# A change to a kernel

A Trainium2 kernel in raw Bass. Each change is traced through the code before it is run; then its result is given, and at the end why.

## The inputs

From the reference program:

~~~python
kernel_name = 'mk_audio_tower_d1_tok_audfeat512_r4_913191'
~~~

The reference program's inputs, by name, type and shape:

~~~text
x: float32 [16, 32, 750]
L0_tok_W_ve: float32 [128, 32]
L0_tok_b_ve: float32 [128]
L0_tok_W_lin: float32 [128, 128]
L0_tok_b_lin: float32 [128]
L0_attn_wq: float32 [128, 128]
L0_attn_bq: float32 [128]
L0_attn_wk: float32 [128, 128]
L0_attn_bk: float32 [128]
L0_attn_wv: float32 [128, 128]
L0_attn_bv: float32 [128]
L0_attn_wg: float32 [128, 128]
L0_attn_bg: float32 [128]
L0_ffn_Wr: float32 [128, 8]
L0_ffn_W1: float32 [8, 128, 512]
L0_ffn_b1: float32 [8, 512]
L0_ffn_W2: float32 [8, 512, 128]
L0_ffn_b2: float32 [8, 128]
~~~

## The kernel

This version passes the check below. Parts that the changes do not touch are left out, as marked.

~~~python
from contextlib import ExitStack
import numpy as np
import concourse.bass as bass
from concourse import mybir
F32 = mybir.dt.float32
BF16 = mybir.dt.bfloat16
I32 = mybir.dt.int32
U32 = mybir.dt.uint32
ALU = mybir.AluOpType
ACT = mybir.ActivationFunctionType
AX_X = mybir.AxisListType.X
B, CH, T, D = 16, 32, 750, 128
H, DH = 8, 16
C = 125
NC = T // C
HALF = NC // 2
N = B * T
E, F, CAP = 8, 512, 1024
# ... lines 19 to 35 left out
        self.no, self.pair, self.slot = no, pair, slot
# ... lines 37 to 42 left out
PER_BLOCK = B // BLOCKS
BATCH = 2
GROUPS = (0, 1), (1, 2), (2, 4), (4, 6), (6, 8)
# ... lines 46 to 52 left out
def unit_order():
    order = [("n0", 0), ("n1", 0), ("w", 0), ("r0", 0), ("r1", 0)]
    for n in range(-1, B + 1):
        own, after, before = 0 <= n < B, n + 1 < B, n >= 1
# ... lines 57 to 82 left out
AT = {u: k for k, u in enumerate(ORDER)}
# ... lines 84 to 90 left out
def constants(lin_T=None, ve=None, lin_bias=None, router=None, projections=None):
# ... lines 92 to 97 left out
    parts = {
# ... lines 99 to 106 left out
        "ident": np.eye(128),
        "projections": laid(projections, 4 * D),
        "ones": np.ones((128, 128)),
# ... lines 110 to 117 left out
        "k_of": np.broadcast_to(np.arange(1, 4)[None, :], (128, 3)),
        "same_twice": 2.0 * (p[:, None] % E == p[None, :] % E),
        "sign_base": np.broadcast_to(np.array([0, T - DVE_PART, T])[None, :], (128, 3)),
# ... lines 121 to 128 left out
        "numbers": np.broadcast_to(np.concatenate([
            np.repeat(np.arange(128), RUN), np.repeat(np.arange(G), RUN),
            (np.arange(B)[None, :] * NC + np.arange(NC)[:, None]).reshape(-1)])[None, :],
            (128, (128 + G) * RUN + TILES)),
    }
    at = 0
# ... lines 135 to 140 left out
def program(nc, x, w1, b1, w2, b2, consts, bias_row, out):
# ... lines 142 to 147 left out
    with ExitStack() as ctx:
# ... lines 149 to 157 left out
        ones16 = sb("ones16", [C, C], BF16)
        def const(name, rows=128):
            at, n = CONSTS[name]
            return cst[0:rows, at:at + n]
        ident = const("ident")
        logits = sb("logits", [C, NC, B * E])
# ... lines 164 to 204 left out
        bank = p1("bank", [128, BANKS, 512])
# ... lines 206 to 249 left out
        def all_steps(step):
            for n in range(-1, B + 2):
                own = n if 0 <= n < B else None
                after = n + 1 if n + 1 < B else None
                before = n - 1 if 1 <= n <= B else None
# ... lines 255 to 257 left out
        def _(sp):
            sp.dma_start(cst[:, 0:FIRST], consts[:, 0:FIRST]).then_inc(embedding_in, 16)
            ident_at = CONSTS["ident"][0]
# ... lines 261 to 265 left out
            def load(it):
                j, lo, slot = it // PER_BLOCK, it % PER_BLOCK * CH, it % PER_BLOCK
                mine = slice(lo, lo + CH)
# ... lines 269 to 273 left out
                for at in (0, 64):
                    sp.dma_start(r_in[slot][at:at + CH, :], smooth[mine, j, :]).then_inc(r_loaded[slot], 16)
# ... lines 276 to 280 left out
                for at in (0, 64):
                    sp.dma_start(e_in[slot][at:at + CH, :], s_norm[j % 2][mine, :]).then_inc(e_loaded[slot], 16)
                    sp.dma_start(e_in[slot][at + CH:at + CH + 1, :],
                                 rstd_rows[j % 2][lo:lo + 1, :]).then_inc(e_loaded[slot], 16)
            load(0)
            def step(n, own, after, before, last):
                if n + 2 < B:
# ... lines 288 to 300 left out
        def _(pe):
            pe.wait_ge(embedding_in, 16 * 2)
            pe.matmul(bank[:, 1, 0:CH + 1], const("lin_T"), const("ve"), start=True, stop=True)
            pe.matmul(bank[:, 2, 0:E], const("centre"), const("router"), start=True, stop=True).then_inc(setup_pe, 1)
            pe.wait_ge(setup_act, 1)
            pe.matmul(bank[:, 3, 0:CH + 1], const("centre"), we_d[:, :], start=True, stop=True).then_inc(setup_pe, 1)
            pe.wait_ge(setup_act, 2)
            centred = wec_d[:, 0:CH].unsqueeze(1).broadcast_to([D, PER_BLOCK, CH])
            for g in range(PER_BLOCK):
                rows = slice(g * CH, (g + 1) * CH)
                pe.matmul(bank[rows, 0, 0:128], wec_d[:, 0:CH], centred, start=True, stop=True, skip_group_check=True)
                pe.matmul(bank[rows, 0, 128:129], wec_d[:, 0:CH], wec_d[:, CH:CH + 1], start=True, stop=True,
                          skip_group_check=True)
            pe.matmul(bank[0:C, 2, 0:1], wec_d[:, CH:CH + 1].broadcast_to([D, C]), wec_d[:, CH:CH + 1],
# ... lines 315 to 318 left out
            def projection_weights():
                pe.wait_ge(consts_in, 16 * 3)
                for at in (0, 64):
                    m = pe.matmul(ps_score[at:at + CH + 1, 1, :], wec_d[:, :], const("projections"), start=True, stop=True)
                m.then_inc(setup_pe, 1)
            def keep_warm(n):
                for k in range(n):
                    pe.matmul(ps_score[:, 3, :], const("centre"), const("projections"), start=True, stop=True)
# ... lines 327 to 335 left out
            def scores(it, b):
# ... lines 337 to 342 left out
                for t in range(BATCH):
                    mine = chunk(first_of(b) + t)
                    for g in range(4):
                        rows = slice(32 * g, 32 * g + 32)
                        m = pe.matmul(ps_score[0:C, g, t * 2 * C:(t + 1) * 2 * C], k_feat[it % 2][rows, mine],
                                      q_pair[it % 2][rows, :, mine], start=True, stop=True, skip_group_check=True)
                m.then_inc(scored, 1)
            def values(it, b):
# ... lines 351 to 355 left out
                for t in range(BATCH):
# ... lines 357 to 359 left out
                    for g in range(4):
                        rows = slice(32 * g, 32 * g + 32)
                        pe.matmul(out[rows, t * C:(t + 1) * C], state[it % 2][rows, :, NC - 2 - c],
                                  q[it % 2][rows, chunk(c)], start=not begun, stop=False, skip_group_check=True)
# ... lines 364 to 366 left out
                for t in range(BATCH):
                    for e in range(2):
                        for g in range(4):
                            rows = slice(32 * g, 32 * g + 32)
                            m = pe.matmul(out[rows, t * C:(t + 1) * C],
# ... lines 372 to 383 left out
            def variance_unit(j):
                pe.wait_ge(read["n1"], j + 1)
                ps = claim("w", j)
                for c in range(NC):
                    m = pe.matmul(ps[0:C, c * PER_BLOCK:(c + 1) * PER_BLOCK], prod[:, chunk(c)], const("block_mean"),
                                  start=True, stop=True)
                m.then_inc(filled["w"], 1)
            def spread_units(j):
                pe.wait_ge(rstd_spread, j + 1)
                for k in range(2):
                    ps = claim(f"r{k}", j)
                    for c in range(HALF):
                        m = pe.transpose(ps[:, chunk(c)],
                                         rstd_wide[:, k * HALF + c, :, :].rearrange("p b c -> p (b c)"), ident[0:C, 0:C])
# ... lines 398 to 408 left out
            def gate_units(it):
                slot = it % PER_BLOCK
                pe.wait_ge(e_loaded[slot], (it // PER_BLOCK + 1) * 64)
                for k, at in enumerate((0, 64)):
                    pe.matmul(claim(f"g{k}", it)[:, 0:HALF * C], w_raw[at:at + CH + 2, 3, :],
                              e_in[slot][at:at + CH + 2, half_of(k)], start=True, stop=True).then_inc(filled[f"g{k}"], 1)
            def token_units(it):
                ps = [claim(f"u{k}", it) for k in range(2)]
                for t in range(2):
                    for k, at in enumerate((0, 64)):
# ... lines 419 to 437 left out
            def output_units(it):
# ... lines 439 to 441 left out
                for c in range(HALF):
                    for k, at in enumerate((0, 64)):
# ... lines 444 to 495 left out
        def _(act):
# ... lines 497 to 501 left out
            act.activation(we_d[:, CH:CH + 1], bank[:, 1, CH:CH + 1], ACT.Identity, bias=const("lin_bias"))
            act.copy(o_rhs[:, D:D + E], bank[:, 2, 0:E]).then_inc(setup_act, 1)
            act.wait_ge(setup_pe, 2)
            act.copy(wec_d[:, :], bank[:, 3, 0:CH + 1]).then_inc(setup_act, 1)
# ... lines 506 to 508 left out
            act.activation(b_eps[:, :], bank[0:C, 2, 0:1], ACT.Identity, bias=const("eps", C),
                           scale=1.0 / D).then_inc(setup_act, 1)
            act.wait_ge(setup_pe, 4)
            act.copy(h_w[0:CH + 1, :], ps_score[0:CH + 1, 0, 0:D + E])
            act.copy(h_w[64:64 + CH + 1, :], ps_score[64:64 + CH + 1, 0, 0:D + E])
            act.wait_ge(setup_pe, 5)
            for at in (0, 64):
                i = act.copy(w_raw[at:at + CH + 1, :, :].rearrange("p k d -> p (k d)"), ps_score[at:at + CH + 1, 1, :])
            i.then_inc(setup_act, 1)
            def features(it, k):
# ... lines 519 to 522 left out
                for e in range(2):
                    act.activation(q_pair[it % 2][:, e, half_of(k)], src, ACT.Copy, scale=const("parity")[:, e:e + 1])
                act.copy(q[it % 2][:, half_of(k)], src).then_inc(read[f"q{k}"], 1)
                act.wait_ge(filled[f"k{k}"], it + 1)
                act.copy(k_feat[it % 2][:, half_of(k)], bank_of(f"k{k}", it)[:, 0:HALF * C]).then_inc(read[f"k{k}"], 1)
            def copy_scores(it, b):
# ... lines 529 to 532 left out
                act.copy(prob[no % 2][:, 2:4, :, :, :].rearrange("p g t e i -> p g (t e i)"),
                         ps_score[0:C, 2:4, 0:BATCH * 2 * C]).then_inc(high_copied, 1)
            def rows(it, k):
# ... lines 536 to 540 left out
                act.copy(row_sb[slot][:, k * HALF:(k + 1) * HALF, 0:D + E],
# ... lines 542 to 550 left out
            def values_out(it, k):
# ... lines 552 to 560 left out
                for e in range(2):
                    i = act.copy(dst[:, :, e, :, e, :], src[:, :, 4:8, e, :])
                i.then_inc(read[f"u{k}"], 1)
            def keep_rstd(j):
# ... lines 565 to 567 left out
                for k in range(2):
                    act.wait_ge(normed, 2 * j + k + 1)
                    act.copy(rstd_rows[j % 2][:, half_of(k)], bank_of(f"r{k}", j)[:, 0:HALF * C]
                             ).then_inc(read[f"r{k}"], 1)
            def keep_logits(it):
                act.wait_ge(row_done, it + 1)
                act.copy(logits[:, :, it * E:(it + 1) * E], row_sb[it % ROW_BUFFERS][:, :, D:D + E]).then_inc(logits_kept, 1)
            keep_rstd(0)
            def step(n, own, after, before, last):
# ... lines 577 to 592 left out
                if before is not None:
                    rows(before, 0)
                    rows(before, 1)
# ... lines 596 to 599 left out
        def _(pool):
# ... lines 601 to 611 left out
            def mask_high(it, b):
# ... lines 613 to 617 left out
                pool.tensor_tensor(high, high, const("mask", C).rearrange("p (g i) -> p g i", g=4)[:, 2:4, :].unsqueeze(2)
                                   .broadcast_to([C, 2, BATCH, 2 * C]), ALU.mult).then_inc(high_masked, 1)
            def first_rstd(j, pieces=range(3)):
# ... lines 621 to 625 left out
                for k in pieces:
                    pool.tensor_tensor(rstd_tok[:, k * n:(k + 1) * n, :].rearrange("p c b -> p (c b)"),
                                       var_tok[:, k * n:(k + 1) * n, :].rearrange("p c b -> p (c b)"),
                                       const("half", C)[:, 0:n * PER_BLOCK], ALU.pow).then_inc(rstd1_done, 1)
            def second_rstd(it):
# ... lines 631 to 633 left out
                pool.tensor_tensor(row_sb[it % ROW_BUFFERS][:, :, RSTD_AT], moments2[:, :, 1], const("half", C)[:, 0:NC],
                                   ALU.pow).then_inc(rstd2_done, 1)
            def decay_gate(it):
                pool.wait_ge(read["g1"], it + 1)
                g = gate[it % 2][:, :].rearrange("p (c i) -> p c i", i=C)
                pool.tensor_tensor(g, g, const("gate_decay").unsqueeze(1).broadcast_to([D, NC, C]),
# ... lines 640 to 662 left out
        def _(dve):
# ... lines 664 to 700 left out
            def spread_rstd(j):
# ... lines 702 to 704 left out
                dve.tensor_copy(rstd_wide[:, :, :, :].rearrange("p c b s -> p (c b) s"),
                                rstd_tok[:, :, :].rearrange("p c b -> p (c b)").unsqueeze(2)
                                .broadcast_to([C, NC * PER_BLOCK, CH])).then_inc(rstd_spread, 1)
# ... lines 708 to 715 left out
            def mask_low(it, b):
# ... lines 717 to 720 left out
                dve.tensor_tensor(prob[no % 2][:, 0:2, :, :, :].rearrange("p g t e i -> p g t (e i)"),
                                  ps_score[0:C, 0:2, 0:BATCH * 2 * C].rearrange("p g (t i) -> p g t i", t=BATCH),
                                  const("mask", C).rearrange("p (g i) -> p g i", g=4)[:, 0:2, :].unsqueeze(2)
                                  .broadcast_to([C, 2, BATCH, 2 * C]), ALU.mult).then_inc(low_masked, 1)
            def gated_out(it, b):
# ... lines 726 to 731 left out
                mine = slice(first_of(b) * C, (first_of(b) + BATCH) * C)
                dve.tensor_tensor(attn[it % 2][:, mine], bank_of(f"a{b}", it)[:, 0:BATCH * C], gate[it % 2][:, mine],
                                  ALU.mult).then_inc(gated, 1)
            def states(it):
# ... lines 736 to 738 left out
                dve.tensor_tensor(products[:, :, :],
                                  bank_of("s", it)[:, 0:(NC - 1) * 32].rearrange("p (m v) -> p v m", v=32),
                                  const("pair_decay").unsqueeze(2).broadcast_to([D, 32, NC - 1]),
# ... lines 742 to 745 left out
                dve.tensor_tensor_scan(state[it % 2][:, :, :].rearrange("p v m -> p (v m)"), const("state_decay"),
                                       products[:, :, :].rearrange("p v m -> p (v m)"), 0.0, ALU.mult,
                                       ALU.add).then_inc(state_done, 1)
            def keys(it, k):
# ... lines 750 to 753 left out
                dve.tensor_tensor(k_tok[:, first:first + 2, :],
                                  bank_of(f"u{k}", it)[0:C, :].rearrange("p (t d) -> p t d", t=2)[:, :, 0:D],
                                  const("k_decay", C).unsqueeze(1).broadcast_to([C, 2, D]),
# ... lines 757 to 772 left out
            def finish_rows(it):
# ... lines 774 to 777 left out
                dve.tensor_tensor(row[:, :, D:D + E], row[:, :, D:D + E],
                                  row[:, :, RSTD_AT].unsqueeze(2).broadcast_to([C, NC, E]), ALU.mult
# ... lines 780 to 785 left out
            dve.tensor_tensor(a_blk[:, :], bank[:, 0, 0:128], const("same_item"), ALU.mult).then_inc(squares_set, 1)
# ... lines 787 to 794 left out
            def step(n, own, after, before, last):
                normed_now = NORM_AT.get(n)
                j = SMOOTH_AT.get(n)
                if n == 0:
                    dve.tensor_copy(numbers16[:, :], const("numbers"))
                    dve.tensor_copy(tri16[:, :], const("rank_tri", C))
                    dve.tensor_copy(ones16[:, :], const("ones", C)[:, 0:C])
# ... lines 802 to 847 left out
        scratch_act = s2("scratch_act", [128, T])
# ... lines 849 to 865 left out
        marks = s2("marks", [C, NC, E, 2, B], BF16)
        reached = s2("reached", [C, E, NC, B], BF16)
        totals = s2("totals", [64, len(GROUPS)])
        ranks = s2("ranks", [C, NC, 2 * 2 * B])
# ... lines 870 to 892 left out
        banks = [psum(f"bank2_{k}", [128, 512]) for k in range(8)]
        ps_idx, ps_T, ps_H, ps_slot, ps_Y = banks[0], banks[1:3], banks[3:5], banks[5], banks[6:8]
# ... lines 895 to 900 left out
        totals_ps = sem("totals_ps")
        totals_kept = sem("totals_kept")
        ranked = sem("ranked")
        rank_step = sem("rank_step")
# ... lines 905 to 913 left out
        exp_sums_done = sem("exp_sums_done")
        sums_spread = sem("sums_spread")
        inverse_done = sem("inverse_done")
        thresholds_set = sem("thresholds_set")
        counted_dve = sem("counted_dve")
        counted_act = sem("counted_act")
        totals_done = sem("totals_done")
        round_step = sem("round_step")
        split_step = sem("split_step")
        hot_step = sem("hot_step")
        slots_kept = sem("slots_kept")
        hot_done = sem("hot_done")
        idx_ps = sem("idx_ps")
        idx_step = sem("idx_step")
        idx_done = sem("idx_done")
        idx_kept = sem("idx_kept")
        taken_in = [[sem(f"taken_in{k}_{half}") for half in range(2)] for k in range(2)]
        taken_normed = sem("taken_normed")
        taken_turned = sem("taken_turned")
        takenT_done = sem("takenT_done")
        hidden_ps = sem("hidden_ps")
        hidden_done = sem("hidden_done")
        weight_step = sem("weight_step")
        weight_done = sem("weight_done")
        y_ps = sem("y_ps")
        y_step = sem("y_step")
        y_done = sem("y_done")
        added = [sem(f"added{k}") for k in range(2)]
# ... lines 942 to 949 stand in the diff
        @block.sync
        def _(sp):
            def load(it):
                one = bass.ds(it.no, 1)
                got = weights_in[it.slot]
                if not early(it, 2):
                    sp.wait_ge(hidden_done, 8 * (it.no - 1))
                sp.dma_start(w1_sb[it.slot][:, :], w1[one].rearrange("a d f -> (a d) f")).then_inc(got, 16)
                sp.dma_start(b1_sb[it.slot][:, :], b1[one].rearrange("a (p t) -> (a p) t", t=FT)).then_inc(got, 16)
                if not early(it, 2):
                    sp.wait_ge(y_ps, 2 * (it.no - 1))
                sp.dma_start(w2_sb[it.slot][:, :, :], w2[one].rearrange("a (p t) d -> (a p) t d", t=FT)).then_inc(got, 16)
                if not early(it, 2):
                    sp.wait_ge(y_done, 2 * (it.no - 1))
                sp.dma_start(b2_sb[it.slot][:, :], b2[one].broadcast_to([128, D])).then_inc(got, 16)
            sp.wait_ge(logits_kept, B)
            for no in range(E):
                load(item(no))
        @block.tensor
        def _(pe):
            pe.wait_ge(logits_kept, B)
            for c in range(NC):
                m = pe.transpose(banks[c // HALF][:, chunk(c % HALF)], logits[:, c, :], ident[0:C, 0:C])
                if c % HALF == HALF - 1:
                    m.then_inc(turned, 1)
            pe.wait_ge(edges_set, 3)
            pe.transpose(banks[2][0:2 * E, 0:C], edges[:, :, :].rearrange("p k e -> p (k e)"), ident[0:C, 0:C]
                         ).then_inc(ends_turned, 1)
            pe.wait_ge(ends_done, 2)
            pe.matmul(banks[3][:, 0:2], const("pick", 2 * E), ends_pair[:, :], start=True, stop=True).then_inc(ends_spread, 1)
            pe.matmul(banks[4][:, 0:E], ends[:, 0:1].broadcast_to([2 * E, 128]), const("less_pick", 2 * E),
                      start=True, stop=True).then_inc(ends_spread, 1)
            def keep_warm(n):
                for k in range(n):
                    pe.matmul(banks[7][:, 0:256], const("centre"), const("projections")[:, 0:256], start=True, stop=True)
            for r in range(ROUNDS):
                pe.wait_ge(thresholds_set, r + 1)
                pe.matmul(banks[5][:, 0:3], const("same_expert"), const("sign_base"), start=True, stop=False,
                          skip_group_check=True)
                keep_warm(2)
                pe.wait_ge(counted_act, r + 1)
                pe.matmul(banks[5][:, 1:3], const("same_expert"), sign_sums[:, :], start=False, stop=False,
                          skip_group_check=True)
                pe.wait_ge(counted_dve, r + 1)
                pe.matmul(banks[5][:, 0:2], const("same_twice"), counts[:, :], start=False, stop=True,
                          skip_group_check=True).then_inc(totals_done, 1)
# ... lines 996 to 1002 stand in the diff
                return marks[:, :, lo:hi, :, :].rearrange("p c e s b -> p c (e s b)"), 2 * (hi - lo) * B
            def count_items(k):
                mine, n = group(k)
# ... lines 1006 to 1024 stand in the diff
            for k in range(2):
                count_items(k)
                rank(k)
            pe.wait_ge(exp_sums_done, 1)
            pe.matmul(banks[4][:, 0:E], const("ones"), exp_sums[:, :], start=True, stop=True).then_inc(sums_spread, 1)
            def index(it):
                pe.wait_ge(idx_done, it.no)
                for t in range(TILES):
                    if t % (TILES // HOT_PARTS) == 0:
                        pe.wait_ge(hot_done, it.no * HOT_PARTS + t // (TILES // HOT_PARTS) + 1)
                    m = pe.matmul(ps_idx[:, 0:2 * G], slot_hot[it.slot][:, t // RUN, :, t % RUN],
                                  block_val[it.slot][:, t // RUN, :, t % RUN],
                                  start=(t == 0), stop=(t == TILES - 1))
# ... lines 1038 to 1045 stand in the diff
                def turn(k):
                    pe.wait_ge(taken_normed, it.no * 2 + k + 1)
                    pe.wait_ge(takenT_done, it.no * 2)
                    for g in range(4):
                        m = pe.transpose(ps_T[k][:, g * 128:(g + 1) * 128], takenN[:, 4 * k + g, :], ident)
                    m.then_inc(taken_turned, 1)
                def first_layer(k):
                    pe.wait_ge(takenT_done, it.no * 2 + k + 1)
                    for f in range(FT):
                        u = k * FT + f
                        pe.wait_ge(hidden_done, it.no * 8 + max(u - 1, 0))
                        pe.matmul(ps_H[u % 2][:, :], w1_sb[it.slot][:, f * 128:(f + 1) * 128],
                                  takenT[:, k * 512:(k + 1) * 512], start=True, stop=True).then_inc(hidden_ps, 1)
# ... lines 1059 to 1065 stand in the diff
                        for f in range(FT):
                            m = pe.matmul(ps_Y[k][:, g * D:(g + 1) * D], hidden[:, f, (4 * k + g) * 128:(4 * k + g + 1) * 128],
                                          w2_sb[it.slot][:, f, :], start=(f == 0), stop=(f == FT - 1),
                                          skip_group_check=True)
                    m.then_inc(y_ps, 1)
                turn(0)
                if it.no and not final(it, last):
                    index(Item(it.no + 1, it.pair + it.slot, 1 - it.slot))
# ... lines 1074 to 1087 stand in the diff
        def _(act):
            for k in range(2):
                act.wait_ge(turned, k + 1)
                act.copy(lg_rows[:, k * HALF * C:(k + 1) * HALF * C], banks[k][:, 0:HALF * C]).then_inc(lg_copied, 1)
            act.wait_ge(ends_spread, 2)
            act.copy(neg_top[:, 1:1 + E], banks[4][:, 0:E]).then_inc(tops_copied, 1)
            act.wait_ge(lg_copied, 2)
            for r in range(ROUNDS):
                act.wait_ge(thresholds_set, r + 1)
                act.activation(scratch_act[:, :], lg_rows[:, :], ACT.Sign, bias=thresholds[r % 2][:, 2:3], scale=-1.0,
                               accum_out=sign_sums[:, 1:2])
                act.activation(scratch_act_part[:, :], lg_rows[:, DVE_PART:T], ACT.Sign, bias=thresholds[r % 2][:, 1:2],
                               scale=-1.0, accum_out=sign_sums[:, 0:1]).then_inc(counted_act, 1)
            act.wait_ge(top_done, 1)
# ... lines 1102 to 1110 stand in the diff
                    act.wait_ge(taken_turned, it.no * 2 - 1 + k)
                for g in range(4 * k, 4 * k + 4):
                    i = act.activation(takenN[:, g, :], taken[it.slot][:, g, 0:D], ACT.Identity,
                                       bias=taken[it.slot][:, g, MEAN_AT:MEAN_AT + 1],
                                       scale=taken[it.slot][:, g, RSTD_AT:RSTD_AT + 1])
                i.then_inc(taken_normed, 1)
            def weights_of(it, k):
                if it.no:
                    act.wait_ge(weight_done, it.no * 2 - 1 + k)
                half = slice(4 * k, 4 * k + 4)
                act.activation(weight_exp[:, half], taken[it.slot][:, half, bass.ds(it.no + D, 1)].rearrange("p g a -> p (g a)"),
                               ACT.Exp, bias=neg_top[:, bass.ds(it.no + 1, 1)]).then_inc(weight_step, 1)
            def copy_turned(it, k):
                act.wait_ge(taken_turned, it.no * 2 + k + 1)
                act.wait_ge(hidden_ps, it.no * 8)
                act.copy(takenT[:, k * 512:(k + 1) * 512], ps_T[k][:, :]).then_inc(takenT_done, 1)
# ... lines 1127 to 1132 stand in the diff
                        act.wait_ge(y_ps, it.no * 2 - 1 + k)
                    for f in range(FT):
                        u = k * FT + f
                        act.wait_ge(hidden_ps, it.no * 8 + u + 1)
                        act.activation(hidden[:, f, k * 512:(k + 1) * 512], ps_H[u % 2][:, :], ACT.Gelu,
                                       bias=b1_sb[it.slot][:, f:f + 1]).then_inc(hidden_done, 1)
                act.wait_ge(weights_in[it.slot], it.pair * 64 + 64)
# ... lines 1140 to 1148 stand in the diff
                    weights_of(after, 0)
                    copy_turned(after, 0)
                    normalise(after, 1)
                    weights_of(after, 1)
            all_experts(step)
        @block.gpsimd
        def _(pool):
            def take(it):
                pool.wait_ge(idx_done, it.no + 1)
                if not early(it, 2):
                    pool.wait_ge(taken_normed, it.no * 2 - 2)
                    pool.wait_ge(weight_step, it.no * 2 - 2)
                for g in range(G):
                    pool.indirect_dma_start(
                        out=taken[it.slot][:, g, :], out_offset=None, in_=rows_dram[:, :],
                        in_offset=bass.IndirectOffsetOnAxis(ap=idx[it.slot][:, g:g + 1], axis=0)).then_inc(taken_in[it.slot][g // 4], 16)
            for k in range(ROW_BUFFERS):
                pool.wait_ge(rows_out[k], len(range(k, B, ROW_BUFFERS)) * 16)
                pool.wait_ge(h2_out[k], len(range(k, B, ROW_BUFFERS)) * 16)
            take(item(0))
            def step(it, last):
                if not final(it, last):
                    after = Item(it.no + 1, it.pair + it.slot, 1 - it.slot)
                    take(after)
                for k, (lo, hi) in enumerate(((0, 4), (4, G))):
                    pool.wait_ge(y_done, it.no * 2 + k + 1)
                    if k == 0:
                        pool.wait_ge(added[1 - it.slot], (it.pair + it.slot) * 128)
                    for g in range(lo, hi):
# ... lines 1178 to 1185 left out
        def _(dve):
            by_expert = logits[:, :, :].rearrange("p c (b e) -> p e (c b)", e=E)
            dve.wait_ge(logits_kept, B)
# ... lines 1189 to 1195 left out
            dve.tensor_reduce(ends[:, :], banks[2][0:2 * E, 0:C], AX_X, ALU.max).then_inc(ends_done, 1)
            dve.wait_ge(ends_done, 1)
            dve.tensor_scalar(ends_pair[:, :], const("side", 2 * E), ends[:, 0:1], None, ALU.mult).then_inc(ends_done, 1)
            dve.wait_ge(ends_spread, 1)
            dve.tensor_reduce(width[1][:, :], banks[3][:, 0:2], AX_X, ALU.add).then_inc(dve_step, 1)
            dve.tensor_scalar(low[:, :], banks[3][:, 1:2], -1.0, None, ALU.mult)
# ... lines 1202 to 1204 left out
            def next_thresholds(k, w):
                return dve.scalar_tensor_tensor(thresholds[k][:, :], const("k_of"), w[:, 0:1],
                                                low[:, 0:1].broadcast_to([128, 3]), ALU.mult, ALU.add)
            def tighten(k, step):
                dve.scalar_tensor_tensor(not_left[:, 0:3], passed[:, :], BIG, thresholds[k][:, :], ALU.mult,
                                         ALU.add).then_inc(round_step, 1)
                dve.wait_ge(round_step, step)
                return dve.tensor_reduce(not_left[:, 3:4], not_left[:, :], AX_X, ALU.min)
            next_thresholds(0, width[0]).then_inc(thresholds_set, 1)
            dve.tensor_copy(not_left[:, 3:4], banks[3][:, 0:1])
            dve.tensor_scalar(neg_top[:, 0:1], banks[3][:, 0:1], -1.0, None, ALU.mult).then_inc(top_done, 1)
            dve.wait_ge(lg_copied, 2)
            for r in range(ROUNDS):
                now, narrower = width[r % 2], width[1 - r % 2]
                dve.wait_ge(thresholds_set, r + 1)
                dve.tensor_scalar(scratch[:, :], lg_rows[:, :], thresholds[r % 2][:, 0:1], None, ALU.is_lt, ALU.add,
                                  accum_out=counts[:, 0:1])
                dve.tensor_scalar(scratch_part[:, :], lg_rows[:, 0:DVE_PART], thresholds[r % 2][:, 1:2], None, ALU.is_lt,
                                  ALU.add, accum_out=counts[:, 1:2]).then_inc(counted_dve, 1)
                dve.tensor_scalar(narrower[:, :], now[:, :], 0.25, None, ALU.mult)
                tighten(1 - r % 2, r * 4 + 1).then_inc(round_step, 1)
                dve.wait_ge(totals_done, r + 1)
                dve.tensor_scalar(passed[:, :], banks[5][:, 0:3], float(2 * (N - CAP)), None, ALU.is_le, ALU.add,
                                  accum_out=n_passed[:, :]).then_inc(round_step, 1)
                dve.wait_ge(round_step, r * 4 + 3)
                dve.scalar_tensor_tensor(low[:, :], n_passed[:, :], now[:, 0:1], low[:, :], ALU.mult,
                                         ALU.add).then_inc(round_step, 1)
                dve.wait_ge(round_step, r * 4 + 4)
                next_thresholds(1 - r % 2, narrower).then_inc(thresholds_set, 1)
            tighten(1, ROUNDS * 4 + 1).then_inc(dve_step, 1)
            def mark(k):
# ... lines 1236 to 1242 stand in the diff
                dve.tensor_tensor(reached[:, lo:hi, :, :], values, least_taken, ALU.is_ge).then_inc(rank_marked, 1)
                dve.wait_ge(sure_marked, k + 1)
                dve.wait_ge(rank_marked, k + 1)
                dve.tensor_tensor(band, reached[:, lo:hi, :, :], sure, ALU.subtract).then_inc(band_marked, 1)
            def place(k):
                lo, hi = GROUPS[k]
                n = hi - lo
                dve.wait_ge(ranked, k + 1)
# ... lines 1251 to 1257 stand in the diff
                to = place_tok[:, lo:hi, :].rearrange("p e (c b) -> p e c b", b=B)
                dve.wait_ge(rank_step, k + 1)
                for e in range(n):
                    i = dve.scalar_tensor_tensor(to[:, e, :, :], own[:, e, :, 0, :], -1.0, own[:, e, :, 1, :], ALU.add, ALU.add)
                i.then_inc(placed, 1)
            dve.wait_ge(limits_spread, 1)
            mark(0)
            mark(1)
            dve.wait_ge(exp_done, 1)
            dve.tensor_scalar(exp_sums[:, :], const("expert_of"), exp_sum[:, 0:1], None, ALU.mult).then_inc(exp_sums_done, 1)
            def split_places(lo, hi, count, step):
                mine = slice(lo, hi)
                dve.wait_ge(placed, count)
                dve.tensor_scalar(block_int[:, mine, :], place_tok[:, mine, :], 7, None, ALU.arith_shift_right)
                dve.tensor_scalar(slot_int[:, mine, :], place_tok[:, mine, :], 127, None,
                                  ALU.bitwise_and).then_inc(split_step, 1)
                dve.wait_ge(split_step, step + 1)
                dve.tensor_copy(block16[:, mine, :], block_int[:, mine, :])
                dve.tensor_copy(slot16[:, mine, :], slot_int[:, mine, :]).then_inc(split_step, 1)
                dve.wait_ge(split_step, step + 2)
            at = 128 * RUN
            slot_nos = numbers16[0:C, 0:at].rearrange("p (s t) -> p s t", t=RUN).unsqueeze(1)
            block_nos = numbers16[0:C, at:at + G * RUN].rearrange("p (s t) -> p s t", t=RUN).unsqueeze(1)
            at += G * RUN
            tile_nos = numbers16[0:C, at:at + TILES].rearrange("p (u t) -> p u t", t=RUN).unsqueeze(2)
            def hot(it, ks=range(HOT_PARTS)):
                mine = bass.ds(it.no, 1)
                if early(it, 2):
                    slots = slot16[:, mine, :].rearrange("p a (u t) -> p (a u) t", t=RUN).unsqueeze(2)
# ... lines 1287 to 1289 left out
                blocks = block16[:, mine, :].rearrange("p a (u t) -> p (a u) t", t=RUN).unsqueeze(2)
                if 0 in ks:
                    dve.wait_ge(hot_done, it.no * HOT_PARTS)
                    if not early(it, 2):
                        dve.tensor_copy(own, slot16[:, mine, :].rearrange("p a t -> p (a t)")).then_inc(slots_kept, 1)
                    dve.tensor_tensor(block_hot[:, :, :, :], block_nos.broadcast_to([C, RUNS, G, RUN]),
                                      blocks.broadcast_to([C, RUNS, G, RUN]), ALU.is_equal).then_inc(hot_step, 1)
# ... lines 1297 to 1299 left out
                    dve.tensor_scalar(block_val[it.slot][:, :, 0:G, :], block_hot[:, :, :, :], const("partition", C), None,
                                      ALU.mult)
                    dve.tensor_tensor(block_val[it.slot][:, :, G:2 * G, :], block_hot[:, :, :, :],
                                      tile_nos.broadcast_to([C, RUNS, G, RUN]), ALU.mult)
                n = RUNS // HOT_PARTS
                if not early(it, 2):
                    dve.wait_ge(slots_kept, it.no - 1)
                for k in ks:
                    runs = slice(k * n, (k + 1) * n)
                    dve.tensor_tensor(slot_hot[it.slot][:, runs, :, :], slot_nos.broadcast_to([C, n, 128, RUN]),
                                      slots[:, runs].broadcast_to([C, n, 128, RUN]), ALU.is_equal).then_inc(hot_done, 1)
            def list_out(it):
                dve.wait_ge(idx_ps, it.no + 1)
                dve.tensor_scalar(idx_tile[:, :], ps_idx[:, G:2 * G], float(C), None, ALU.mult).then_inc(idx_step, 1)
                if not early(it, 2):
                    for half in range(2):
                        dve.wait_ge(taken_in[it.slot][half], it.pair * 64)
                    dve.wait_ge(idx_kept, it.no - 1)
                dve.wait_ge(idx_step, it.no + 1)
                dve.tensor_tensor(idx[it.slot][:, :], idx_tile[:, :], ps_idx[:, 0:G], ALU.add).then_inc(idx_done, 1)
            place(0)
            split_places(0, 1, 1, 0)
            hot(item(0))
            place(1)
            dve.wait_ge(sums_spread, 1)
            dve.reciprocal(inv_sum[:, :], banks[4][:, 0:E]).then_inc(inverse_done, 1)
            list_out(item(0))
            split_places(1, 2, 2, 2)
# ... lines 1328 to 1346 stand in the diff
                    dve.wait_ge(weight_step, it.no * 2 + k + 1)
                    dve.tensor_scalar(weight[:, half], weight_exp[:, half], inv_sum[:, bass.ds(it.no, 1)], None,
                                      ALU.mult).then_inc(weight_done, 1)
                    if k == 0:
                        if not early(it, 2):
                            dve.wait_ge(added[it.slot], it.pair * 128)
                        dve.wait_ge(idx_done, it.no + 1)
                        dve.tensor_copy(idx_add[it.slot][:, :], idx[it.slot][:, :]).then_inc(idx_kept, 1)
                    dve.wait_ge(y_ps, it.no * 2 + k + 1)
                    dve.tensor_tensor(y_sum[:, half, :], ps_Y[k][:, :].rearrange("p (g d) -> p g d", d=D),
                                      b2_sb[it.slot][:, :].unsqueeze(1).broadcast_to([128, 4, D]), ALU.add
                                      ).then_inc(y_step, 1)
                    dve.wait_ge(y_step, it.no * 2 + k + 1)
# ... lines 1360 to 1368 stand in the diff
                if it.no == 0:
                    hot(Item(it.no + 2, it.pair + 1, it.slot), (2,))
            all_experts(step)
        body.close()
_INS = ["x", "L0_ffn_W1", "L0_ffn_b1", "L0_ffn_W2", "L0_ffn_b2"]
def kernel(**inputs):
    import concourse.bacc as bacc
    from concourse.bass_utils import run_bass_kernel_spmd
    nc = bacc.Bacc("TRN2", target_bir_lowering=False, num_devices=1)
    data = {name: np.ascontiguousarray(inputs[name]) for name in _INS}
    data["L0_ffn_W1"] = np.ascontiguousarray(
        data["L0_ffn_W1"].reshape(E, D, 128, FT).transpose(0, 1, 3, 2).reshape(E, D, F))
    data["consts"] = constants(
        lin_T=inputs["L0_tok_W_lin"].T,
        ve=np.concatenate([inputs["L0_tok_W_ve"], inputs["L0_tok_b_ve"][:, None]], axis=1),
        lin_bias=inputs["L0_tok_b_lin"][:, None], router=inputs["L0_ffn_Wr"],
        projections=np.concatenate([inputs[f"L0_attn_w{k}"].T for k in "qkvg"], axis=1))
    data["bias_row"] = np.concatenate([inputs[f"L0_attn_b{k}"] for k in "qkvg"])[None, :]
    arrays, args = {}, []
    for name, a in data.items():
        arrays[f"in_{name}"] = a
        args.append(nc.dram_tensor(f"in_{name}", a.shape, mybir.dt.from_np(a.dtype), kind="ExternalInput").ap())
    args.append(nc.dram_tensor("out", (B, T, D), F32, kind="ExternalOutput").ap())
    program(nc, *args)
    r = run_bass_kernel_spmd(nc, [arrays], core_ids=[0])
    return r.results[0]["out"]
~~~

## The check

Each version is built for the chip and then run in the instruction-level simulator with its race detector on. The run must end, and the outputs must be finite and agree with the reference within bounds. A version can fail by a data race, a semaphore race, a deadlock, NaN or inf, wrong values, a read of memory that it has not written, or a refusal by the build. The simulator fills memory that was never written with NaN and refuses most reads of bytes that still belong to an earlier tile.

## Change 1, to the kernel above

~~~diff
--- before.py
+++ after.py
@@ -942,8 +942,9 @@
         weights_in = [sem(f"weights_in{k}") for k in range(2)]
         def final(it, last):
             return last and it.slot == 1
-        def rank_bank(k):
-            return banks[7 if k in (1, 3, 4) else 6]
+        def rank_out(k, n):
+            at = 64 if k >= 3 else 0
+            return banks[(6, 7, 6, 0, 0)[k]][0:C, at:at + NC * n].rearrange("p (c j) -> p c j", c=NC)
         def all_experts(step):
             for no in range(E):
                 step(item(no), no >= E - 2)
@@ -996,7 +997,7 @@
                 keep_warm(1)
             pe.wait_ge(dve_step, 3)
             for k, limit in enumerate((not_left[:, 3:4], low[:, 0:1])):
-                m = pe.transpose(banks[2][0:C, k * 128:(k + 1) * 128], limit.broadcast_to([128, C]), ident)
+                m = pe.transpose(banks[5][0:C, 192 + k * 128:192 + (k + 1) * 128], limit.broadcast_to([128, C]), ident)
             m.then_inc(limits_spread, 1)
             def group(k):
                 lo, hi = GROUPS[k]
@@ -1006,19 +1007,19 @@
                 pe.wait_ge(sure_marked, k + 1)
                 pe.wait_ge(band_marked, k + 1)
                 for c in range(NC):
-                    m = pe.matmul(banks[1][0:n, k:k + 1], mine[:, c, :], ones16[:, 0:1], start=(c == 0), stop=(c == NC - 1),
+                    m = pe.matmul(banks[0][0:n, 32 + k:33 + k], mine[:, c, :], ones16[:, 0:1], start=(c == 0), stop=(c == NC - 1),
                                   skip_group_check=True)
                 m.then_inc(totals_ps, 1)
             def rank(k):
                 mine, n = group(k)
-                out = rank_bank(k)[0:C, 0:NC * n].rearrange("p (c j) -> p c j", c=NC)
-                if k >= 2:
-                    pe.wait_ge(rank_step, 1 if k == 2 else k)
+                out = rank_out(k, n)
+                if k in (2, 4):
+                    pe.wait_ge(rank_step, 1 if k == 2 else 4)
                 pe.matmul(out, tri16[:, :], mine, start=True, stop=False, skip_group_check=True)
                 for c in range(1, NC):
                     pe.matmul(out[:, c:, :], ones16[:, :], mine[:, c - 1, :].unsqueeze(1).broadcast_to([C, NC - c, n]),
                               start=False, stop=False, skip_group_check=True)
-                pe.wait_ge(totals_kept, min(k + 1, 3))
+                pe.wait_ge(totals_kept, k + 1)
                 pe.matmul(out, totals[0:n, k:k + 1].broadcast_to([n, C]),
                           const("rank_before", n)[:, 0:n].unsqueeze(1).broadcast_to([n, NC, n]), start=False, stop=True,
                           skip_group_check=True).then_inc(ranked, 1)
@@ -1038,8 +1039,7 @@
                 m.then_inc(idx_ps, 1)
             index(item(0))
             index(item(1))
-            for k in range(2, len(GROUPS)):
-                count_items(k)
+            count_items(2)
             rank(2)
             pe.wait_ge(inverse_done, 1)
             def step(it, last):
@@ -1059,7 +1059,7 @@
                 def second_layer(k):
                     pe.wait_ge(hidden_done, it.no * 8 + 4 * k + 4)
                     if it.no == 0:
-                        pe.wait_ge(rank_step, 3 + 2 * k)
+                        pe.wait_ge(rank_step, 3)
                     else:
                         pe.wait_ge(y_done, it.no * 2 - 1 + k)
                     for g in range(4):
@@ -1074,14 +1074,16 @@
                 pe.wait_ge(weights_in[it.slot], it.pair * 64 + 64)
                 first_layer(0)
                 if it.no == 0:
-                    rank(3)
                     second_layer(0)
-                    rank(4)
                     turn(1)
                 else:
                     turn(1)
                     second_layer(0)
+                if it.no in (1, 2):
+                    count_items(it.no + 2)
                 first_layer(1)
+                if it.no in (1, 2):
+                    rank(it.no + 2)
                 second_layer(1)
             all_experts(step)
         @block.scalar
@@ -1102,9 +1104,9 @@
             act.wait_ge(counted_act, ROUNDS)
             act.activation(scratch_act[:, :], lg_rows[:, :], ACT.Exp, bias=neg_top[:, 0:1],
                            accum_out=exp_sum[:, :]).then_inc(exp_done, 1)
-            for k in range(2):
+            for k, rows in enumerate((2 * B, 2 * B, 4 * B)):
                 act.wait_ge(totals_ps, k + 1)
-                act.copy(totals[0:2 * B, k:k + 1], banks[1][0:2 * B, k:k + 1]).then_inc(totals_kept, 1)
+                act.copy(totals[0:rows, k:k + 1], banks[0][0:rows, 32 + k:33 + k]).then_inc(totals_kept, 1)
             def normalise(it, k):
                 act.wait_ge(taken_in[it.slot][k], it.pair * 64 + 64)
                 if it.no:
@@ -1127,6 +1129,7 @@
             normalise(item(0), 0)
             weights_of(item(0), 0)
             copy_turned(item(0), 0)
+            act.activation(scratch_act[:, 0:1], const("ones")[:, 0:1], ACT.Gelu)
             def step(it, last):
                 def hide(k):
                     if it.no:
@@ -1140,9 +1143,10 @@
                 hide(0)
                 if it.no == 0:
                     normalise(it, 1)
-                    weights_of(it, 1)
                 copy_turned(it, 1)
                 hide(1)
+                if it.no == 0:
+                    weights_of(it, 1)
                 if not final(it, last):
                     after = Item(it.no + 1, it.pair + it.slot, 1 - it.slot)
                     normalise(after, 0)
@@ -1236,7 +1240,7 @@
                 lo, hi = GROUPS[k]
                 n = hi - lo
                 values = logits[:, :, :].rearrange("p c (b e) -> p e c b", e=E)[:, lo:hi, :, :]
-                above, least_taken = (banks[2][0:C, j * 128:(j + 1) * 128].rearrange("p (b e) -> p e b", e=E)[:, lo:hi, :]
+                above, least_taken = (banks[5][0:C, 192 + j * 128:192 + (j + 1) * 128].rearrange("p (b e) -> p e b", e=E)[:, lo:hi, :]
                                       .unsqueeze(2).broadcast_to([C, n, NC, B]) for j in range(2))
                 sure, band = (marks[:, :, lo:hi, j, :].rearrange("p c e b -> p e c b") for j in range(2))
                 dve.tensor_tensor(sure, values, above, ALU.is_gt).then_inc(sure_marked, 1)
@@ -1251,7 +1255,7 @@
                 if k:
                     dve.wait_ge(placed, k)
                 m = 2 * n * B
-                dve.tensor_tensor(ranks[:, :, 0:m], rank_bank(k)[0:C, 0:NC * m].rearrange("p (c j) -> p c j", c=NC),
+                dve.tensor_tensor(ranks[:, :, 0:m], rank_out(k, m),
                                   marks[:, :, lo:hi, :, :].rearrange("p c e s b -> p c (e s b)"), ALU.mult
                                   ).then_inc(rank_step, 1)
                 own = ranks[:, :, 0:m].rearrange("p c (e s b) -> p e c s b", s=2, b=B)
@@ -1328,19 +1332,18 @@
             hot(item(1))
             mark(2)
             list_out(item(1))
-            mark(3)
-            mark(4)
-            dve.wait_ge(totals_ps, len(GROUPS))
-            dve.tensor_copy(totals[:, 2:], banks[1][0:64, 2:len(GROUPS)]).then_inc(totals_kept, 1)
             place(2)
             split_places(2, 4, 3, 4)
             def step(it, last):
                 if it.no and not final(it, last):
                     list_out(Item(it.no + 1, it.pair + it.slot, 1 - it.slot))
+                if it.no in (1, 2):
+                    mark(it.no + 2)
+                if it.no in (2, 3):
+                    place(it.no + 1)
+                    split_places(2 * it.no, 2 * it.no + 2, it.no + 2, 2 * it.no + 2)
                 if not last:
                     hot(Item(it.no + 2, it.pair + 1, it.slot), (0,) if it.no == 0 else (0, 1))
-                if it.no == 0:
-                    place(3)
                 for k, half in enumerate((slice(0, 4), slice(4, G))):
                     if it.no:
                         dve.wait_ge(y_done, it.no * 2 - 1 + k)
@@ -1360,9 +1363,11 @@
                     dve.tensor_tensor(y[it.slot][:, half, :], y_sum[:, half, :],
                                       weight[:, half].unsqueeze(2).broadcast_to([128, 4, D]), ALU.mult
                                       ).then_inc(y_done, 1)
+                    if k == 0 and it.no in (1, 2):
+                        dve.wait_ge(totals_ps, it.no + 3)
+                        dve.tensor_copy(totals[:, it.no + 2:it.no + 3], banks[0][0:4 * B, it.no + 34:it.no + 35]
+                                        ).then_inc(totals_kept, 1)
                     if it.no == 0 and k == 0:
-                        place(4)
-                        split_places(4, E, len(GROUPS), 6)
                         hot(Item(it.no + 2, it.pair + 1, it.slot), (1,))
                     elif k == 0 and not last:
                         hot(Item(it.no + 2, it.pair + 1, it.slot), (2,))
~~~

### Trace

1. The hunks in order:
   - `rank_out` replaces `rank_bank`: k=0 uses bank 6, k=1 bank 7, k=2 bank 6, and k=3 and 4 use bank 0 from column 64.
   - The limit transposes move from bank 2 to bank 5, columns 192:448.
   - `count_items` moves from bank 1 column k to bank 0 column 32+k. `rank` waits on `rank_step` only for k=2 and 4, and on `totals_kept` k+1.
   - PE's preamble keeps only `count_items(2)`. Counts 3 and 4 move to steps 1 and 2.
   - `second_layer` in step 0 waits on `rank_step` 3 for both halves.
   - `rank(3)` and `rank(4)` move to steps 1 and 2, after `first_layer(1)`.
   - ACT copies totals 0 to 2, adds a one-column Gelu, and runs `weights_of(0, 1)` after `hide(1)`.
   - DVE's `mark` reads bank 5 and `place` uses `rank_out`. `mark(3)`/`mark(4)` move to steps 1 and 2, `place(3)`/`place(4)` to steps 2 and 3. DVE copies totals 3 and 4.

2. Shapes. NC=6, B=16. `n` is 2(hi-lo)B: 32 for groups 0 and 1, 64 for groups 2 to 4. `rank_out(3, 64)` spans columns 64 to 64+384=448, inside 512. The count columns are 32 to 36. `ps_idx` is `banks[0]`, columns 0:16, as G=8 follows from CAP 1024 over tiles of 128. All three regions of bank 0 are byte-disjoint. `totals` is [64, 5], and ACT's rows 32, 32, 64 match `n`. The shapes close.

3. Do the limits in bank 5 survive until `mark(4)`? The threshold totals use columns 0:3, and the transposes wait for `dve_step` 3, after the last `tighten`. No printed line writes columns 192:448 later. `ps_slot` is bank 5, and the lines that might use it are left out. On the printed lines this closes.

4. Can `totals_kept` be met by different increments? ACT makes 1 to 3. DVE makes 4 after `totals_ps` 4, which PE produces after `rank(2)` has waited for `totals_kept` 3. DVE makes 5 later in its own queue. The chain is ordered, so no semaphore race arises here.

5. Does the moved order deadlock?
   - Preamble: DVE runs `hot(item(1))`, `mark(2)`, `list_out(item(1))`, `place(2)`. PE runs `index(item(1))`, `count_items(2)`, `rank(2)`, and ACT supplies `totals_kept` 3.
   - Step 1: PE's `second_layer(0)` gives `y_ps` 3, DVE finishes y, then waits for `totals_ps` 4. PE's `count_items(3)` supplies it without needing that copy. `rank(3)` then gets `totals_kept` 4.
   - Step 2: `place(3)` needs `ranked` 4 from step 1. `split_places(4, 6, 4, 6)` precedes `hot` of item 4. The earlier split calls end at `split_step` 6, so the waits for 7 and 8 fit.
   - Step 3: `place(4)` and `split_places(6, 8, 5, 8)` precede `hot` of item 5, and so of items 6 and 7.
   - ACT: `weights_of(0, 1)` after `hide(1)` needs only PE's `first_layer(1)`, which does not wait for weights.
   No cycle is found.

6. The added Gelu writes `scratch_act[:, 0:1]` after the Exp wrote it. DVE waits `exp_done` 1 before `list_out(item(0))`. That leads through `idx_done`, the pool's `take` and `taken_in` to ACT's `normalise(item(0), 0)`, ahead of the Gelu. The write is ordered.

7. Accumulation bits in bank 0. `count_items`, `index` and `rank` each open with `start=True`, which clears bits over the bank. Does one open inside another? PE issues each group whole, and nothing else in bank 0 comes between a group's first and last matmul. Cleared bits leave finished data alone, so the values survive.

8. Is bank 0 shared by two engines at once? The Trainium skill's PSUM page says TensorE writes and VectorE reads on one bank and 32-partition quadrant collide even at disjoint columns, and that guarding must go by bank. DVE's preamble is `mark(2)`, then `list_out(item(1))`. The latter opens with `dve.wait_ge(idx_ps, it.no + 1)`, that is `idx_ps` 2, and reads `ps_idx[:, G:2 * G]`, then `ps_idx[:, 0:G]`, on all 128 partitions of bank 0.

   PE finishes `index(item(1))`, raising `idx_ps` to 2, then goes to `count_items(2)`. Its waits are `sure_marked` 3 and `band_marked` 3, both raised by `mark(2)`, which stands ahead of `list_out(item(1))` on DVE. PE then writes `banks[0][0:64, 34:35]` with six matmuls.

   Does PE wait for `idx_done` 2 in between? That wait belongs to `index(it)`, whose next call is item 2 in step 1. Nothing orders the six writes against the two reads, and both start from the same event, `idx_ps` 2. Before the change these counts went to bank 1. The suspicion stands: partitions 0 to 63, bank 0, two engines.

9. Further cases of the same kind. In step 1, DVE copies `banks[0][0:4 * B, 35:36]` after `totals_ps` 4. PE's `rank(3)` issues its `start=True` matmul to bank 0, column 64 on, before its wait for `totals_kept` 4. In step 2, `mark(4)` comes before `place(3)`, so PE's `count_items(4)` may write bank 0 while `place(3)` reads it. In step 1's own order, `list_out(item 2)` precedes `mark(3)`, so `count_items(3)` is safe from that read.

10. The `second_layer` wait of `rank_step` 3 covers bank 6 (`place(2)`) and bank 7 (`place(1)`), and `rank(4)` waits for `rank_step` 4 before it overwrites group 3. Those close.

11. Weighing: values, counts and waits otherwise agree. What remains is bank 0 shared without order, met first at `count_items(2)` against `list_out(item(1))`, where the two engines are released together on any schedule in which `mark(2)` finishes first. The byte ranges are disjoint, so a detector that looked only at bytes would let it through. The forecast is a race reported as a PSUM bank conflict.

Verdict before the run: it fails with a data race (chance of passing: 32 in 100).

### Result

The version failed with a data race.

~~~text
PsumBankConflict: PSUM bank conflict (core 0): DVE READ(bank2_0) and the earlier PE WRITE(bank2_0) both use PSUM bank 0, partitions 0-31, and nothing orders them: the earlier instruction is PE instruction #2607 and engine DVE is only synchronized with PE instructions through #2601.
Prior Instruction I-5549 :  PE Matmult out=[dt.float32@bank2_0_set+34:[[512, 64], [1, 1]]] in=[dt.bfloat16@ones16_set:[[125, 125], [1, 1]], dt.bfloat16@marks_set+1344:[[1536, 125], [1, 64]]] start_tensor_calc=False stop_tensor_calc=True tile_size=(128, 64) tile_position=(0, 0)  update:S[totals_ps]++1
Current Instruction I-7854 : DVE TensorScalarPtr wait:S[idx_ps]>=2 out=[dt.float32@idx_tile_set:[[8, 128], [1, 8]]] in=[dt.float32@bank2_0_set+8:[[512, 128], [1, 8]], 125] op0=AluOpType.mult reverse0=False op1=AluOpType.bypass reverse1=False apply_transpose=False is_tensor_scalar_addr=False is_scalar_tensor_tensor=False is_tensor_tensor_scan=False negate_second_output=False  update:S[idx_step]++1
~~~

## Why change 1 failed

Another version passed the same check. Against the failing version:

~~~diff
--- before.py
+++ after.py
@@ -1006,15 +1006,21 @@
                 mine, n = group(k)
                 pe.wait_ge(sure_marked, k + 1)
                 pe.wait_ge(band_marked, k + 1)
+                if k == 3:
+                    pe.wait_ge(idx_done, 3)
+                if k == 4:
+                    pe.wait_ge(rank_step, 4)
                 for c in range(NC):
-                    m = pe.matmul(banks[0][0:n, 32 + k:33 + k], mine[:, c, :], ones16[:, 0:1], start=(c == 0), stop=(c == NC - 1),
+                    m = pe.matmul(banks[1 if k < 3 else 0][0:n, 32 + k:33 + k], mine[:, c, :], ones16[:, 0:1], start=(c == 0), stop=(c == NC - 1),
                                   skip_group_check=True)
                 m.then_inc(totals_ps, 1)
             def rank(k):
                 mine, n = group(k)
                 out = rank_out(k, n)
-                if k in (2, 4):
-                    pe.wait_ge(rank_step, 1 if k == 2 else 4)
+                if k == 2:
+                    pe.wait_ge(rank_step, 1)
+                if k >= 3:
+                    pe.wait_ge(totals_kept, k + 1)
                 pe.matmul(out, tri16[:, :], mine, start=True, stop=False, skip_group_check=True)
                 for c in range(1, NC):
                     pe.matmul(out[:, c:, :], ones16[:, :], mine[:, c - 1, :].unsqueeze(1).broadcast_to([C, NC - c, n]),
@@ -1030,6 +1036,8 @@
             pe.matmul(banks[4][:, 0:E], const("ones"), exp_sums[:, :], start=True, stop=True).then_inc(sums_spread, 1)
             def index(it):
                 pe.wait_ge(idx_done, it.no)
+                if it.no in (4, 5):
+                    pe.wait_ge(rank_step, it.no)
                 for t in range(TILES):
                     if t % (TILES // HOT_PARTS) == 0:
                         pe.wait_ge(hot_done, it.no * HOT_PARTS + t // (TILES // HOT_PARTS) + 1)
@@ -1106,7 +1114,7 @@
                            accum_out=exp_sum[:, :]).then_inc(exp_done, 1)
             for k, rows in enumerate((2 * B, 2 * B, 4 * B)):
                 act.wait_ge(totals_ps, k + 1)
-                act.copy(totals[0:rows, k:k + 1], banks[0][0:rows, 32 + k:33 + k]).then_inc(totals_kept, 1)
+                act.copy(totals[0:rows, k:k + 1], banks[1][0:rows, 32 + k:33 + k]).then_inc(totals_kept, 1)
             def normalise(it, k):
                 act.wait_ge(taken_in[it.slot][k], it.pair * 64 + 64)
                 if it.no:
~~~

The fault is two engines using PSUM bank 0 with nothing ordering them. `count_items(2)` now writes `banks[0][0:n, 32 + k:33 + k]`, column 34 on 64 partitions. `list_out(item(1))` reads the same bank as `ps_idx`.

`idx_ps` 2 releases that read. PE raises it at the end of `index(item(1))` and goes straight on to `count_items(2)`. Its waits, `sure_marked` 3 and `band_marked` 3, are met by `mark(2)`, which stands ahead of `list_out(item(1))` on DVE. The next PE wait on `idx_done` is in `index` of item 2, in step 1.

The message fits: the write is at `+34` and updates `totals_ps`, and the read at `+8` waits `S[idx_ps]>=2`. DVE is ordered with PE only through #2601, and six count matmuls after that reach #2607.

The repair's `banks[1 if k < 3 else 0]`, with ACT's copy moved to `banks[1]`, takes this write out of bank 0. That is a cure.

The deciding rule, in the message and on the Trainium skill's PSUM page, goes by bank and 32-partition quadrant, not bytes. By that page a TensorE write overlapping a VectorE read there raises `PSUM_COLLISION` even at disjoint columns, and the reader mostly gets wrong data. By that account a run on a chip would go wrong whenever the two overlap; no such run is shown.

The trace in hindsight. Step 8 decided it: it named the write at column 34, the `ps_idx` read and the shared release by `idx_ps` 2, exactly the reported pair.

Step 9's further races were not run to a message. The passing version has neither: `rank` for `k >= 3` waits `totals_kept` k+1 before its first matmul, and `count_items(4)` waits `rank_step` 4 before writing. It also adds `idx_done` 3 before `count_items(3)`, a place step 9 closed by DVE queue order; whether that wait was needed is not run.

Step 3 leaned on left-out lines for `ps_slot`. Step 2 inferred G=8, which the read of eight columns at `+8` bears out.

To carry over. When a change moves small PSUM results into a bank that another engine reads, check every pair of engines on that bank and quadrant for a semaphore order, however disjoint the columns. Include the write that follows, on the producer's own queue, the increment that releases the read.
